# Semaphore declarations in the projection, node-scaling, gate and routing phases, and local names in the mixer's constructor

A Trainium2 kernel in raw Bass, reviewed for correctness before it was run.

## The reference

~~~python
import numpy as np
import jax
import jax.numpy as jnp
def _softmax(x, axis=-1):
    return jax.nn.softmax(x, axis=axis)
def _gelu(x):
    return jax.nn.gelu(x, approximate=True)
def _silu(x):
    return jax.nn.silu(x)
def _sigmoid(x):
    return jax.nn.sigmoid(x)
def _layernorm(x, axis=-1, eps=1e-05):
    m = jnp.mean(x, axis=axis, keepdims=True)
    v = jnp.var(x, axis=axis, keepdims=True)
    return (x - m) / jnp.sqrt(v + eps)
def _scatter_add(tgt, idx, src, axis=0):
    return tgt.at[idx].add(src)
def _segment_sum(src, seg, n):
    return jax.ops.segment_sum(src, seg, n)
kernel_name = 'mk_gps_d1_gnn_r8_a391cb'
def setup_inputs(seed: int=0):
    np.random.seed(seed)
    _w = jnp.asarray
    def _rec_inputs():
        import jax
        import jax.numpy as jnp
        _gk = jax.random.key(seed)
        x = -5.39e-05 + 0.9998 * jax.random.normal(jax.random.fold_in(_gk, 1), (12500, 256), jnp.float32)
        _s = jax.random.randint(jax.random.fold_in(_gk, 2), (100000,), 0, 12500, jnp.int32)
        _d = jax.random.randint(jax.random.fold_in(_gk, 3), (100000,), 0, 12500, jnp.int32)
        _loop = jnp.arange(12500, dtype=jnp.int32)
        src = jnp.concatenate([_s, _d, _loop])
        dst = jnp.concatenate([_d, _s, _loop])
        _o = jnp.argsort(dst, stable=True)
        src = src[_o]
        dst = dst[_o]
        return (x, src, dst)
    x, src, dst = _rec_inputs()
    def _L0_gnn_setup():
        import jax, jax.numpy as jnp
        import numpy as np
        NUM_NODES = 12500
        IN_CH = 256
        HIDDEN = 128
        OUT_CH = 256
        NUM_EDGES = 400000
        def gcn_conv(x, W, b, src, dst, num_nodes):
            h = x @ W
            loop = jnp.arange(num_nodes, dtype=src.dtype)
            s = jnp.concatenate([src, loop])
            d = jnp.concatenate([dst, loop])
            deg = jax.ops.segment_sum(jnp.ones_like(d, dtype=h.dtype), d, num_segments=num_nodes)
            dinv = jnp.where(deg > 0, jax.lax.rsqrt(deg), 0.0)
            norm = dinv[s] * dinv[d]
            msg = h[s] * norm[:, None]
            out = jax.ops.segment_sum(msg, d, num_segments=num_nodes)
            return out + b
        key = jax.random.key(seed)
        k1, k2, k3, k4 = jax.random.split(key, 4)
        edge_index = jax.random.randint(k1, (2, NUM_EDGES), 0, NUM_NODES, dtype=jnp.int64)
        node_features = jax.random.normal(k2, (NUM_NODES, IN_CH), dtype=jnp.float32)
        W1 = jax.random.normal(k3, (IN_CH, HIDDEN), dtype=jnp.float32) * (1.0 / np.sqrt(IN_CH))
        b1 = jnp.zeros((HIDDEN,), dtype=jnp.float32)
        W2 = jax.random.normal(k4, (HIDDEN, OUT_CH), dtype=jnp.float32) * (1.0 / np.sqrt(HIDDEN))
        b2 = jnp.zeros((OUT_CH,), dtype=jnp.float32)
        return {'node_features': node_features, 'W1': W1, 'b1': b1, 'W2': W2, 'b2': b2, 'edge_index': edge_index}
    _L0_gnn_all = _L0_gnn_setup()
    _L0_gnn_in = {k: v for k, v in _L0_gnn_all.items() if k in ('W1', 'b1', 'W2', 'b2')}
    del _L0_gnn_all
    def _L0_mix_setup():
        import jax, jax.numpy as jnp
        import numpy as np
        N, F, C, H = (32, 512, 256, 8)
        D = C // H
        EPS_ATTN = 1e-06
        EPS_LN = 1e-05
        def layer_norm(x, g, b):
            mu = jnp.mean(x, axis=-1, keepdims=True)
            var = jnp.var(x, axis=-1, keepdims=True)
            return (x - mu) * jax.lax.rsqrt(var + EPS_LN) * g + b
        key = jax.random.key(seed)
        ks = jax.random.split(key, 8)
        s = 1.0 / np.sqrt(C)
        return {'x': jax.random.normal(ks[0], (N, F, C), jnp.float32), 'Wqkv': jax.random.uniform(ks[1], (3 * C, C), jnp.float32, -s, s), 'ln1_g': jnp.ones((C,), jnp.float32), 'ln1_b': jnp.zeros((C,), jnp.float32), 'W1': jax.random.uniform(ks[2], (C, C), jnp.float32, -s, s), 'b1': jax.random.uniform(ks[3], (C,), jnp.float32, -s, s), 'W2': jax.random.uniform(ks[4], (C, C), jnp.float32, -s, s), 'b2': jax.random.uniform(ks[5], (C,), jnp.float32, -s, s), 'ln2_g': jnp.ones((C,), jnp.float32), 'ln2_b': jnp.zeros((C,), jnp.float32)}
    _L0_mix_all = _L0_mix_setup()
    _L0_mix_in = {k: v for k, v in _L0_mix_all.items() if k in ('Wqkv', 'ln1_g', 'ln1_b', 'W1', 'b1', 'W2', 'b2', 'ln2_g', 'ln2_b')}
    del _L0_mix_all
    def _L0_ffn_setup():
        import jax, jax.numpy as jnp
        import numpy as np
        B, S, D, E, H, K = (4, 512, 256, 8, 512, 2)
        key = jax.random.key(seed)
        ks = jax.random.split(key, 6)
        x = jax.random.normal(ks[0], (B, S, D), jnp.float32)
        Wg = jax.random.normal(ks[1], (D, E), jnp.float32) * 0.02
        bg = jnp.zeros((E,), jnp.float32)
        W1 = jax.random.normal(ks[2], (E, D, H), jnp.float32) * 0.02
        b1 = jnp.zeros((E, H), jnp.float32)
        W2 = jax.random.normal(ks[3], (E, H, D), jnp.float32) * 0.02
        b2 = jnp.zeros((E, D), jnp.float32)
        return {'x': x, 'Wg': Wg, 'bg': bg, 'W1': W1, 'b1': b1, 'W2': W2, 'b2': b2}
    _L0_ffn_all = _L0_ffn_setup()
    _L0_ffn_in = {k: v for k, v in _L0_ffn_all.items() if k in ('Wg', 'bg', 'W1', 'b1', 'W2', 'b2')}
    del _L0_ffn_all
    return {'x': x, 'src': src, 'dst': dst, 'L0_gnn_W1': _L0_gnn_in['W1'], 'L0_gnn_b1': _L0_gnn_in['b1'], 'L0_gnn_W2': _L0_gnn_in['W2'], 'L0_gnn_b2': _L0_gnn_in['b2'], 'L0_mix_Wqkv': _L0_mix_in['Wqkv'], 'L0_mix_ln1_g': _L0_mix_in['ln1_g'], 'L0_mix_ln1_b': _L0_mix_in['ln1_b'], 'L0_mix_W1': _L0_mix_in['W1'], 'L0_mix_b1': _L0_mix_in['b1'], 'L0_mix_W2': _L0_mix_in['W2'], 'L0_mix_b2': _L0_mix_in['b2'], 'L0_mix_ln2_g': _L0_mix_in['ln2_g'], 'L0_mix_ln2_b': _L0_mix_in['ln2_b'], 'L0_ffn_Wg': _L0_ffn_in['Wg'], 'L0_ffn_bg': _L0_ffn_in['bg'], 'L0_ffn_W1': _L0_ffn_in['W1'], 'L0_ffn_b1': _L0_ffn_in['b1'], 'L0_ffn_W2': _L0_ffn_in['W2'], 'L0_ffn_b2': _L0_ffn_in['b2']}
def reference(x, src, dst, L0_gnn_W1, L0_gnn_b1, L0_gnn_W2, L0_gnn_b2, L0_mix_Wqkv, L0_mix_ln1_g, L0_mix_ln1_b, L0_mix_W1, L0_mix_b1, L0_mix_W2, L0_mix_b2, L0_mix_ln2_g, L0_mix_ln2_b, L0_ffn_Wg, L0_ffn_bg, L0_ffn_W1, L0_ffn_b1, L0_ffn_W2, L0_ffn_b2):
    import jax
    import jax.numpy as jnp
    def _L0_gnn_ref(node_features, W1, b1, W2, b2, edge_index):
        import jax, jax.numpy as jnp
        import numpy as np
        NUM_NODES = 12500
        IN_CH = 256
        HIDDEN = 128
        OUT_CH = 256
        NUM_EDGES = 400000
        def gcn_conv(x, W, b, src, dst, num_nodes):
            h = x @ W
            loop = jnp.arange(num_nodes, dtype=src.dtype)
            s = jnp.concatenate([src, loop])
            d = jnp.concatenate([dst, loop])
            deg = jax.ops.segment_sum(jnp.ones_like(d, dtype=h.dtype), d, num_segments=num_nodes)
            dinv = jnp.where(deg > 0, jax.lax.rsqrt(deg), 0.0)
            norm = dinv[s] * dinv[d]
            msg = h[s] * norm[:, None]
            out = jax.ops.segment_sum(msg, d, num_segments=num_nodes)
            return out + b
        src, dst = (edge_index[0], edge_index[1])
        x = gcn_conv(node_features, W1, b1, src, dst, NUM_NODES)
        x = jax.nn.relu(x)
        x = gcn_conv(x, W2, b2, src, dst, NUM_NODES)
        return x
    def _L0_mix_ref(x, Wqkv, ln1_g, ln1_b, W1, b1, W2, b2, ln2_g, ln2_b):
        import jax, jax.numpy as jnp
        import numpy as np
        N, F, C, H = (32, 512, 256, 8)
        D = C // H
        EPS_ATTN = 1e-06
        EPS_LN = 1e-05
        def layer_norm(x, g, b):
            mu = jnp.mean(x, axis=-1, keepdims=True)
            var = jnp.var(x, axis=-1, keepdims=True)
            return (x - mu) * jax.lax.rsqrt(var + EPS_LN) * g + b
        n, f, c = x.shape
        qkv = jnp.einsum('nfc,oc->nfo', x, Wqkv)
        q, k, v = jnp.split(qkv, 3, axis=-1)
        q = q.reshape(n, f, H, D)
        k = k.reshape(n, f, H, D)
        v = v.reshape(n, f, H, D)
        q = jax.nn.elu(q) + 1.0
        k = jax.nn.elu(k) + 1.0
        kv = jnp.einsum('nshd,nshm->nhmd', k, v)
        ksum = jnp.sum(k, axis=1)
        z = 1.0 / (jnp.einsum('nlhd,nhd->nlh', q, ksum) + EPS_ATTN)
        t = jnp.einsum('nlhd,nhmd,nlh->nlhm', q, kv, z)
        t = t.reshape(n, f, c)
        x1 = layer_norm(t + x, ln1_g, ln1_b)
        h = jax.nn.gelu(jnp.einsum('nfc,oc->nfo', x1, W1) + b1, approximate=False)
        y = jnp.einsum('nfc,oc->nfo', h, W2) + b2
        return layer_norm(y + x1, ln2_g, ln2_b)
    def _L0_ffn_ref(x, Wg, bg, W1, b1, W2, b2):
        import jax, jax.numpy as jnp
        import numpy as np
        B, S, D, E, H, K = (4, 512, 256, 8, 512, 2)
        Bv, Sv, Dv = x.shape
        gate_scores = x @ Wg + bg
        _, idx = jax.lax.top_k(gate_scores, K)
        mask = jax.nn.one_hot(idx, E, dtype=x.dtype).sum(axis=-2)
        xf = x.reshape(-1, Dv)
        mf = mask.reshape(-1, E)
        h = jax.nn.gelu(jnp.einsum('td,edh->teh', xf, W1) + b1[None], approximate=False)
        y = jnp.einsum('teh,ehd->ted', h, W2) + b2[None]
        out = jnp.einsum('ted,te->td', y, mf)
        return out.reshape(Bv, Sv, Dv)
    edge_index = jnp.stack([src, dst])
    xn = _layernorm(x, axis=-1)
    x = x + _L0_gnn_ref(xn, L0_gnn_W1, L0_gnn_b1, L0_gnn_W2, L0_gnn_b2, edge_index) + _L0_mix_ref(xn[None], L0_mix_Wqkv, L0_mix_ln1_g, L0_mix_ln1_b, L0_mix_W1, L0_mix_b1, L0_mix_W2, L0_mix_b2, L0_mix_ln2_g, L0_mix_ln2_b)[0]
    x = x + _L0_ffn_ref(_layernorm(x, axis=-1)[None], L0_ffn_Wg, L0_ffn_bg, L0_ffn_W1, L0_ffn_b1, L0_ffn_W2, L0_ffn_b2)[0]
    return x
_drawn_inputs = setup_inputs
def setup_inputs(seed=0):
    import zlib
    import numpy as np
    out = dict(_drawn_inputs(seed))
    spreads = {'L0_gnn_b1': (0.0, 0.279),
     'L0_gnn_b2': (0.0, 0.1),
     'L0_mix_ln1_g': (1.0, 0.2),
     'L0_mix_ln1_b': (0.0, 0.1),
     'L0_mix_ln2_g': (1.0, 0.2),
     'L0_mix_ln2_b': (0.0, 0.1),
     'L0_ffn_bg': (0.0, 0.1),
     'L0_ffn_b1': (0.0, 0.456),
     'L0_ffn_b2': (0.0, 0.1)}
    factors = {'L0_mix_Wqkv': 7.707, 'L0_mix_b1': 6.372, 'L0_mix_b2': 2.686}
    for name, (base, spread) in spreads.items():
        noise = np.random.default_rng([zlib.crc32(name.encode()), seed]).standard_normal(out[name].shape)
        drawn = base * np.exp(spread * noise) if base else spread * noise
        out[name] = jnp.asarray(drawn.astype(out[name].dtype))
    for name, factor in factors.items():
        out[name] = (out[name] * factor).astype(out[name].dtype)
    return out
~~~

## The kernel before

This version passed the check below.

Parts that the change does not touch are left out, as marked.

~~~python
from contextlib import ExitStack
import concourse.bass as bass
from concourse import mybir
F32 = mybir.dt.float32
BF16 = mybir.dt.bfloat16
I32 = mybir.dt.int32
ALU = mybir.AluOpType
ACT = mybir.ActivationFunctionType
AX = mybir.AxisListType
DVE_ONLY = (mybir.EngineType.DVE,)
PE_ONLY = (mybir.EngineType.PE,)
ds = bass.ds
P = 125
ROWS16 = 112
EPS_LN = 1e-5
EPS_ATTN = 1e-6
class Steps:
    def __init__(self, eng, sem, base, per_body):
        self.eng, self.sem, self.base, self.n, self.per_body = eng, sem, base, 0, per_body
    def did(self, ins):
        ins.then_inc(self.sem, 1)
        self.n += 1
# ... lines 23 to 35 left out
class Kernel:
# ... lines 37 to 46 left out
    def sb(self, name, shape, dt=F32):
        return self.ctx.enter_context(self.nc.sbuf_tensor(name, shape, dt))
    def sem(self, name):
        self.phase_sems.append(self.nc.alloc_semaphore(name=name))
# ... lines 51 to 56 left out
    def dram(self, name, shape, dt=F32):
        return self.nc.dram_tensor(name, shape, dt, kind="Internal").ap()
# ... lines 59 to 86 left out
    def allocate(self):
        NT, ET, EPT, F, C = self.NT, self.ET, self.EPT, self.F, self.C
        self.bank = [self.ctx.enter_context(self.nc.psum_tensor(f"bank{i}", [128, 512], F32)) for i in range(8)]
# ... lines 90 to 113 left out
        NE, H = self.t["ffn_W1"].shape[1], self.t["ffn_W1"].shape[3]
# ... lines 115 to 152 left out
    def setup(self):
# ... lines 154 to 159 left out
        NBLK = ET // 100
# ... lines 161 to 183 left out
        with nc.Block() as block:
# ... lines 185 to 195 left out
            def _(pool):
# ... lines 197 to 200 left out
                nc.gpsimd.iota(self.iota[:, :], pattern=[[1, 128]], base=0, channel_multiplier=0,
                               allow_small_or_imprecise_dtypes=True).then_inc(made, 1)
                for out, m in ((self.lo_is, P), (self.hi_is, NT)):
                    nc.gpsimd.iota(out, pattern=[[1, m], [0, EPT]], base=0, channel_multiplier=0,
                                   allow_small_or_imprecise_dtypes=True).then_inc(made, 1)
                nc.gpsimd.memset(self.ones[:, :], 1.0).then_inc(made, 1)
                nc.gpsimd.memset(self.kvbd[:, :, :], 0.0).then_inc(made, 1)
                pool.wait_ge(idn, 2)
                nc.gpsimd.memset(self.held[:, :], 0.0).then_inc(made, 1)
                pool.wait_ge(made, 6)
            @block.tensor
            def _(pe):
# ... lines 213 to 215 left out
                for a in range(2):
                    for b0 in range(0, NBLK, 4):
# ... lines 218 to 223 left out
                        n += 1
                pe.wait_ge(made, 5)
                pe.wait_ge(taken, n)
                for c in range(4):
# ... lines 228 to 232 left out
                nc.tensor.matmul(self.bank[0][0:1, 0:1], found, self.ones[0:P, 0:1], start=True,
                                 stop=True).then_inc(counted, 1)
            @block.vector
            def _(dve):
# ... lines 237 to 273 left out
                    w = ET // 4
                    dve.wait_ge(starts_out, 4)
                    nc.vector.tensor_tensor(self.dstT[:, k * w:(k + 1) * w], self.dstT[:, k * w:(k + 1) * w],
                                            self.bank[4 + k][0:P, 0:w], ALU.subtract).then_inc(taken, 1)
                dve.wait_ge(taken, n + 4)
                v = Steps(dve, strays, 0, 5)
                v.did(nc.vector.tensor_scalar(tmp, self.dstT[:, :], 0.0, None, ALU.is_lt))
                v.settle()
                v.did(nc.vector.scalar_tensor_tensor(out=tmp, in0=self.dstT[:, :], scalar=P - 1.0, in1=tmp, op0=ALU.is_gt,
                                                     op1=ALU.add))
                v.settle()
                v.did(nc.vector.scalar_tensor_tensor(out=whole, in0=whole, scalar=1.0, in1=tmp, op0=ALU.add,
                                                     op1=ALU.mult))
                v.settle()
                v.did(nc.vector.tensor_scalar(whole, whole, 1.0, None, ALU.subtract))
                v.did(nc.vector.tensor_reduce(found, tmp, AX.X, ALU.add))
                v.end()
                nc.vector.memset(self.stray_count[:, :], 0).then_inc(counted, 1)
                dve.wait_ge(counted, 2)
                nc.vector.tensor_copy(self.stray_count[0:1, 0:1], self.bank[0][0:1, 0:1]).then_inc(counted, 1)
                dve.wait_ge(counted, 3)
    def project(self):
        nc, t, NT, EPT, F, C = self.nc, self.t, self.NT, self.EPT, self.F, self.C
        s = {k: self.sem("p1_" + k) for k in (
            "stats", "var", "ln", "rstd", "scaled", "shift", "xn", "xn_turned", "xnT", "h", "h1", "hot", "hist", "zeroed", "counted")}
        RX = 8
        x_in, xn_st = ([self.sem(f"p1_{k}{b}") for b in range(RX // 2)] for k in ("x_in", "xn_stored"))
        xT_st = [self.sem(f"p1_xnT_stored{b}") for b in range(2)]
        take = self.carve(self.work)
        xb2, xn2 = ([take(2 * C)[0:P].rearrange("p (b c) -> p b c", c=C) for _ in range(RX // 2)] for _ in range(2))
        xb, xn = ([buf[b // 2][:, b % 2, :] for b in range(RX)] for buf in (xb2, xn2))
        small = take(40)[0:P]
        st = [small[:, 8 * b:8 * b + 6] for b in range(2)]
        mv = [small[:, 16 + 4 * b:18 + 4 * b] for b in range(2)]
        rstd, scaled, shift = ([small[:, 24 + 2 * a + b:25 + 2 * a + b] for b in range(2)] for a in range(3))
        xnT, zer, ohl, ohh = self.xnT, self.zer, self.ohl, self.ohh
        turn, hbank, hist = self.bank[0:2], self.bank[2:4], self.bank[4]
        with nc.Block() as block:
            @block.sync
            def _(sp):
                def load(n, slot, r):
                    if slot % 2 == 0:
                        if not isinstance(n, int) or n >= RX:
                            sp.wait_ge(s["xn"], n - (RX - 2))
                        move_rows(sp, xb2[slot // 2], self.pair_rows(t["x"], n), x_in[slot // 2])
                def store(n, slot, r):
                    if slot % 2 == 0:
                        sp.wait_ge(s["xn"], n + 2)
                        move_rows(sp, self.pair_rows(self.d_xn, n), xn2[slot // 2], xn_st[slot // 2])
                def store_turned(n, slot, r):
                    sp.wait_ge(s["xnT"], n + 1)
                    sp.dma_start(self.d_xnT[ds(n, 1), :, :].rearrange("a p f -> (a p) f"),
                                 xnT[slot % 2].rearrange("p k n -> p (k n)")).then_inc(xT_st[slot % 2], 16)
                self.pipeline(sp, [(0, load), (5, store), (5, store_turned)], NT, RX)
                for b in range(RX // 2):
# ... lines 329 to 332 left out
            def _(dve):
                nc.vector.memset(zer, 0.0).then_inc(s["zeroed"], 1)
                dve.sem_inc(s["hist"], 2)
                def stats(n, slot, r):
                    par = slot % 2
                    dve.wait_ge(x_in[slot // 2], r * 32 + 32)
                    nc.vector.bn_stats(st[par], xb[slot]).then_inc(s["stats"], 1)
                    dve.wait_ge(s["hist"], n + 1)
                    nc.vector.tensor_tensor(ohl[par], spread(self.lo[:, ds(n * EPT, EPT)], 1, P), self.lo_is,
                                            ALU.is_equal).then_inc(s["hot"], 1)
                    dve.wait_ge(s["stats"], n + 1)
                    nc.vector.tensor_tensor(ohh[par], spread(self.hi[:, ds(n * EPT, EPT)], 1, NT), self.hi_is,
                                            ALU.is_equal).then_inc(s["hot"], 1)
                    if not isinstance(n, int) or n > 1:
                        dve.wait_ge(s["scaled"], n - 1)
                        nc.vector.memset(small[0:1, 32:33], 0.0)
                    nc.vector.bn_aggr(mv[par], st[par]).then_inc(s["var"], 1)
                self.pipeline(dve, [(0, stats)], NT, RX)
                dve.wait_ge(s["hist"], NT + 2)
                nc.vector.tensor_scalar(self.dinv[:, :], hist[0:P, 0:NT], 1.0, None, ALU.add).then_inc(s["counted"], 1)
                dve.wait_ge(s["counted"], 1)
            @block.gpsimd
            def _(pool):
                def shift_of(n, par, r):
                    pool.wait_ge(s["rstd"], n + 1)
                    nc.gpsimd.tensor_tensor(scaled[par], mv[par][:, 0:1], rstd[par], ALU.mult).then_inc(s["scaled"], 1)
                    pool.wait_ge(s["scaled"], n + 1)
                    if not isinstance(n, int) or n > 1:
                        pool.wait_ge(s["xn"], n - 1)
                    nc.gpsimd.tensor_tensor(shift[par], self.zeros[:, 0:1], scaled[par],
                                            ALU.subtract).then_inc(s["shift"], 1)
                self.pipeline(pool, [(0, shift_of)], NT)
            @block.tensor
            def _(pe):
                pe.wait_ge(s["zeroed"], 1)
                nc.tensor.matmul(hist[0:P, 0:NT], zer[:, 0:P], zer[:, 0:NT], start=True, stop=False, skip_group_check=True)
                def turned(n, slot, r):
                    par = slot % 2
                    pe.wait_ge(s["xn"], n + 1)
                    for k in range(2):
                        mm = nc.tensor.transpose(turn[par][:, k * P:(k + 1) * P], xn[slot][:, k * 128:(k + 1) * 128],
                                                 self.ident[0:P, 0:P])
                    mm.then_inc(s["xn_turned"], 1)
                def counts(n, slot, r):
                    par = slot % 2
                    pe.wait_ge(s["hot"], n * 2 + 2)
                    for e in range(EPT):
                        mm = nc.tensor.matmul(hist[0:P, 0:NT], ohl[par][:, :, e], ohh[par][:, :, e], start=False,
                                              stop=False, skip_group_check=True)
                    mm.then_inc(s["hist"], 1)
                def h1(n, slot, r):
                    par = slot % 2
                    pe.wait_ge(s["xnT"], n + 1)
                    for k in range(2):
                        mm = nc.tensor.matmul(hbank[par][0:P, 0:F], xnT[par][:, k, :], self.gW1[:, k, :],
# ... lines 388 to 391 left out
            def _(act):
                nc.scalar.preload_act_table_set("natural_log_exp_and_others")
                def inverse(n, slot, r):
                    par = slot % 2
                    act.wait_ge(s["var"], n + 1)
                    if not isinstance(n, int) or n > 1:
                        act.wait_ge(s["xn"], n - 1)
                    self.inverse_std(act, rstd[par], mv[par][:, 1:2], s["ln"], n + 1, s["rstd"])
                def norm(n, slot, r):
                    par = slot % 2
                    act.wait_ge(s["shift"], n + 1)
                    act.wait_ge(s["rstd"], n + 1)
                    act.wait_ge(x_in[slot // 2], r * 32 + 32)
                    if not isinstance(n, int) or n >= RX:
                        act.wait_ge(s["xn_turned"], n - (RX - 1))
                        act.wait_ge(xn_st[slot // 2], r * 32)
                    nc.scalar.activation(xn[slot], xb[slot], ACT.Identity, scale=rstd[par],
                                         bias=shift[par]).then_inc(s["xn"], 1)
                def keep_turned(n, slot, r):
                    par = slot % 2
                    act.wait_ge(s["xn_turned"], n + 1)
                    if not isinstance(n, int) or n > 1:
                        act.wait_ge(xT_st[par], (r * (RX // 2) + slot // 2) * 16)
                        act.wait_ge(s["h"], n - 1)
                    nc.scalar.activation(xnT[par], turn[par][:, 0:2 * P].rearrange("p (k n) -> p k n", k=2),
                                         ACT.Copy).then_inc(s["xnT"], 1)
                def keep_h1(n, slot, r):
                    par = slot % 2
                    act.wait_ge(s["h"], n + 1)
                    nc.scalar.activation(self.nodes1[0:P, ds(n * F, F)], hbank[par][0:P, 0:F], ACT.Copy).then_inc(s["h1"], 1)
                self.pipeline(act, [(0, inverse), (1, norm), (2, keep_turned), (3, keep_h1)], NT, RX)
                act.wait_ge(s["h1"], NT)
    def scale_nodes(self):
        nc, NT, F = self.nc, self.NT, self.F
        dinv_made, cleared, scaled, stored = self.sem("dinv_made"), self.sem("aggT_cleared"), self.sem("g1_scaled"), self.sem("g1_stored")
        CH = 10
        W = NT // CH
        g1 = self.nodes1[0:P, :].rearrange("p (n f) -> p n f", f=F)
        table = self.t_g1.rearrange("(n p) f -> p n f", p=P)
        def scale(eng, c):
            w = slice(c * W, (c + 1) * W)
            eng.tensor_tensor(g1[:, w, :], g1[:, w, :], spread(self.dinv[:, w], 2, F),
                              ALU.mult).then_inc(scaled, 1)
        with nc.Block() as block:
            @block.gpsimd
            def _(pool):
                nc.gpsimd.memset(self.aggT[:, :], 0.0).then_inc(cleared, 1)
                pool.wait_ge(cleared, 1)
            @block.scalar
            def _(act):
                nc.scalar.activation(self.dinv[:, :], self.dinv[:, :], ACT.Sqrt).then_inc(dinv_made, 1)
            @block.vector
            def _(dve):
                dve.wait_ge(dinv_made, 1)
                nc.vector.reciprocal(self.dinv[:, :], self.dinv[:, :]).then_inc(dinv_made, 1)
                dve.wait_ge(dinv_made, 2)
                for c in range(CH):
                    scale(nc.vector, c)
            @block.sync
            def _(sp):
                for c in range(CH):
                    w = slice(c * W, (c + 1) * W)
                    sp.wait_ge(scaled, c + 1)
                    for a, b in ((0, ROWS16), (ROWS16, P)):
                        sp.dma_start(table[a:b, w, :], g1[a:b, w, :]).then_inc(stored, 16)
                sp.wait_ge(stored, 32 * CH)
    def aggregate(self, name, table, beside=None):
        nc, NT, EPT = self.nc, self.NT, self.EPT
        SL, WB = self.SLOTS, 2
# ... lines 461 to 464 left out
        with self.nc.Block() as block:
# ... lines 466 to 480 left out
            def _(pe):
                if beside:
                    beside.pe_start(pe)
                def pair(i):
                    for par in range(2):
                        n = i * 2 + par
                        pe.wait_ge(hot, n + 1)
                        for e in range(EPT):
                            k = par * EPT + e
# ... lines 490 to 501 left out
            def _(dve):
# ... lines 503 to 505 left out
                def hots(n, par):
                    nc.vector.tensor_tensor(onehot[par][:, :, :], spread(self.iota[:, 0:P], 1, EPT),
                                            spread(self.dstT[:, ds(n * EPT, EPT)], 2, P),
                                            ALU.is_equal).then_inc(hot, 1)
                def indices(n, par):
                    nc.vector.tensor_copy(idx[par][:, :], self.srcT[:, ds(n * EPT, EPT)]).then_inc(indexed, 1)
# ... lines 512 to 548 left out
    def strays(self, name, table):
        nc, NT, ET = self.nc, self.NT, self.ET
        W = 4 * P
        NQ = NT // 4
# ... lines 553 to 562 left out
        with nc.Block() as block:
# ... lines 564 to 592 left out
            def _(dve):
                for sem in (summed, chain, added):
                    dve.sem_inc(sem, 1)
                with if_any(dve, mybir.EngineType.DVE):
                    dve.wait_ge(dst_in, 16)
                    dve.wait_ge(ready, 1)
                    with dve.Fori(0, ET) as j:
                        dve.wait_ge(chain, j * (NQ + 1) + 1)
                        nc.vector.tensor_copy(rel, dst[:, ds(j, 1)]).then_inc(chain, 1)
                        with dve.Fori(0, NQ) as q:
                            n = j * NQ + q
                            dve.wait_ge(chain, n + j + 2)
                            nc.vector.tensor_tensor(hot, column, rel.broadcast_to((P, W)), ALU.is_equal).then_inc(hots, 1)
                            dve.wait_ge(hots, n + 1)
                            nc.vector.tensor_scalar(rel, rel, float(W), None, ALU.subtract).then_inc(chain, 1)
                            dve.wait_ge(summed, n + 2)
                            dve.wait_ge(added, n + 1)
                            at = self.aggT[:, ds(q * W, W)]
                            nc.vector.tensor_tensor(at, at, self.bank[0][:, 0:W], ALU.add).then_inc(added, 1)
    def load_experts(self, sp, step):
        t, NE, H = self.t, self.NE, self.H
        W = self.W1e.rearrange("p (e w) -> p e w", e=NE)
# ... lines 615 to 619 left out
    def load_W2(self, sp, e0, e1):
        w = self.H // 128 * self.C
        sp.dma_start(self.W2e[:, e0 * w:e1 * w], self.t["ffn_W2"].rearrange("p e c d -> p (e c d)")[:, e0 * w:e1 * w])\
            .then_inc(self.W2_in, 16)
    def zero_slots(self, sp, part, first, tiles):
        rows = self.d_xs[part][ds(first * P, tiles * P), :].rearrange("(j p) c -> p j c", p=P)
        sp.dma_start(rows, spread(self.zeros[0:P, :], 1, tiles)).then_inc(self.slots_zeroed, 16)
    def between(self):
        nc, NT, F = self.nc, self.NT, self.F
        G = 4
# ... lines 630 to 638 left out
        NG = NT // G
# ... lines 640 to 648 left out
        with nc.Block() as block:
# ... lines 650 to 669 left out
            def _(dve):
                dve.sem_inc(biased, 2)
                dve.sem_inc(kept, 2)
                def group(g, par, r, first):
# ... lines 674 to 681 left out
                    if not first:
                        dve.wait_ge(stored[par], r * 32)
                        dve.wait_ge(turned, g - 1)
                    nc.vector.scalar_tensor_tensor(out=g2[par], in0=a1[par], scalar=0.0, in1=d, op0=ALU.max,
# ... lines 686 to 699 left out
                    act.wait_ge(turned, g + 1)
                    act.wait_ge(brought, g + 1)
                    nc.scalar.activation(self.aggT[:, ds(g * (G * P), G * P)], turns[par][:, 0:G * P],
                                         ACT.Copy).then_inc(kept, 1)
                self.pipeline(act, [(0, bring), (2, keep)], NG)
                act.wait_ge(kept, NG + 2)
            @block.sync
            def _(sp):
                def store(g, par):
                    sp.wait_ge(ready, g + 1)
                    for a, b in ((0, ROWS16), (ROWS16, P)):
                        sp.dma_start(table[a:b, ds(g * G, G), :], g2[par][a:b, :, :]).then_inc(stored[par], 16)
                with sp.Fori(0, (NG - 1) // 2) as i:
                    for par in range(2):
                        store(i * 2 + par, par)
                store(NG - 1, 0)
                sp.wait_ge(stored[0], 32 * ((NG + 1) // 2))
                sp.wait_ge(stored[1], 32 * (NG // 2))
    def gate(self, part, mover=None):
        nc, NT, C, NE = self.nc, self.NTP, self.C, self.NE
        n0 = part * NT
        s = {k: self.sem(f"p5_{part}_{k}") for k in (
            "brought", "gnn", "x2", "stats", "var", "ln", "rstd", "xm", "xm_turned", "xmT", "score", "scored")}
        RX = 8
        x_in, x2_st, xm_st = ([self.sem(f"p5_{part}_{k}{b}") for b in range(RX // 2)] for k in ("x_in", "x2_stored", "xm_stored"))
        take = self.carve(self.work)
        spare = [self.carve(self.onehot[b][:, :, :].rearrange("p a b -> p (a b)")) for b in range(2)]
        xb2, x22, xm2 = ([piece(2 * C)[0:P].rearrange("p (b c) -> p b c", c=C) for _ in range(RX // 2)]
                         for piece in (take, spare[0], spare[1]))
        xb, x2, xm = ([buf[b // 2][:, b % 2, :] for b in range(RX)] for buf in (xb2, x22, xm2))
        agg = [take(P) for _ in range(2)]
        xmT = [take(2 * P).rearrange("p (k n) -> p k n", k=2) for _ in range(2)]
        small = take(48)[0:P]
        RS = 4
        st = [small[:, 8 * b:8 * b + 6] for b in range(RS)]
        mv = [small[:, 32 + 2 * b:34 + 2 * b] for b in range(RS)]
        rstd = [small[:, 40 + b:41 + b] for b in range(RS)]
        scratch = small[0:1, 44:45]
        gbank, turn, sbank = self.bank[0:2], self.bank[2:4], self.bank[4:6]
        with nc.Block() as block:
            @block.sync
            def _(sp):
                if mover:
                    self.load_W2(sp, 0, self.W2_early)
                def load(n, slot, r):
                    if slot % 2 == 0:
                        if not isinstance(n, int) or n >= RX:
                            sp.wait_ge(s["x2"], n - (RX - 2))
                        move_rows(sp, xb2[slot // 2], self.pair_rows(self.d_xmix, n + n0), x_in[slot // 2])
# ... lines 749 to 756 left out
                for b in range(RX // 2):
                    stores = len(range(2 * b, NT, RX))
                    sp.wait_ge(x2_st[b], 32 * stores)
                    sp.wait_ge(xm_st[b], 32 * stores)
                if mover:
                    mover.sync_end(sp)
                    sp.wait_ge(self.W2_in, 16)
            if mover:
                @block.gpsimd
# ... lines 766 to 768 left out
            def _(act):
# ... lines 770 to 775 left out
                def inverse(n, slot, r):
                    act.wait_ge(s["var"], n + 1)
                    self.inverse_std(act, rstd[slot], mv[slot][:, 1:2], s["ln"], n + 1, s["rstd"])
                def keep_turned(n, slot, r):
# ... lines 780 to 815 left out
            def _(dve):
                def x2_stats(n, slot, r):
                    par = slot % 2
                    dve.wait_ge(x_in[slot // 2], r * 32 + 32)
                    if not isinstance(n, int) or n >= RX:
                        dve.wait_ge(x2_st[slot // 2], r * 32)
                        dve.wait_ge(s["xm"], n - (RX - 1))
                    dve.wait_ge(s["gnn"], n + 1)
                    nc.vector.scalar_tensor_tensor(out=x2[slot], in0=gbank[par][0:P, 0:C], scalar=self.dinv[:, ds(n + n0, 1)],
                                                   in1=xb[slot], op0=ALU.mult, op1=ALU.add).then_inc(s["x2"], 1)
                    dve.wait_ge(s["x2"], n + 1)
                    nc.vector.bn_stats(st[slot % RS], x2[slot]).then_inc(s["stats"], 1)
                    if not isinstance(n, int) or n >= RS:
                        dve.wait_ge(s["xm"], n - (RS - 1))
                    dve.wait_ge(s["stats"], n + 1)
                    nc.vector.memset(scratch, 0.0)
                    nc.vector.bn_aggr(mv[slot % RS], st[slot % RS]).then_inc(s["var"], 1)
                def norm(n, slot, r):
                    dve.wait_ge(s["rstd"], n + 1)
                    if not isinstance(n, int) or n >= RX:
                        dve.wait_ge(s["xm_turned"], n - (RX - 1))
                        dve.wait_ge(xm_st[slot // 2], r * 32)
                    nc.vector.tensor_scalar(xm[slot], x2[slot], mv[slot % RS][:, 0:1], rstd[slot % RS], ALU.subtract,
                                            ALU.mult).then_inc(s["xm"], 1)
                def scored(n, slot, r):
                    dve.wait_ge(s["score"], n + 1)
                    nc.vector.tensor_tensor(self.gates[:, ds((n + n0) * NE, NE)], sbank[slot % 2][0:P, 0:NE], self.bg[:, :],
                                            ALU.add).then_inc(s["scored"], 1)
                self.pipeline(dve, [(0, x2_stats), (2, norm), (6, scored)], NT, RX)
                dve.wait_ge(s["scored"], NT)
    def route(self, part):
        nc, NE, NT, ST = self.nc, self.NE, self.NTP, self.STP
        nodes = slice(part * NT, (part + 1) * NT)
        chain, made, counted, W2_in = (self.sem(f"p6_{part}_{k}") for k in ("chain", "made", "counted", "W2_in"))
        take = self.carve(self.rows_flat[0:P, :])
        grid = lambda flat: flat.rearrange("p (n e) -> p n e", e=NE)
        take(self.NT * NE)
        gates = grid(self.gates)[:, nodes, :]
        first, second, upto, tmp, mark = (grid(take(NT * NE)) for _ in range(5))
        best, ones8 = take(NT), take(NT)
        more = self.carve(self.work)
        fits = more(NE * NT)[0:P].rearrange("p (e j) -> p e j", e=NE)
        past = more(ST * NE)[0:1]
        tile_no, tiles125 = more(ST)[0:1], more(NT)[0:P]
        rank8, per, total, ntile, upto8, base, own = (more(NE)[0:P] for _ in range(7))
        low, eidf = more(128), more(ST)[0:1]
        sums = self.bank[0]
        with nc.Block() as block:
            if part == self.PARTS - 1:
                @block.sync
                def _(sp):
                    self.load_W2(sp, self.W2_early, NE)
                    sp.wait_ge(self.W2_in, 32)
            @block.gpsimd
            def _(pool):
                nc.gpsimd.affine_select(out=low, in_=self.ones[:, :], compare_op=ALU.is_gt, fill=0.0, base=0,
                                        pattern=[[1, 128]], channel_multiplier=-1).then_inc(made, 1)
                nc.gpsimd.iota(tile_no, pattern=[[1, ST]], base=0, channel_multiplier=0,
                               allow_small_or_imprecise_dtypes=True).then_inc(made, 1)
                nc.gpsimd.iota(tiles125, pattern=[[P, NT]], base=0, channel_multiplier=0,
                               allow_small_or_imprecise_dtypes=True).then_inc(made, 1)
                pool.wait_ge(made, 3)
            @block.tensor
            def _(pe):
                pe.wait_ge(made, 3)
                pe.wait_ge(counted, 1)
                nc.tensor.matmul(sums[0:P, 0:NE], low[0:P, 0:P], per, start=True, stop=True)
                nc.tensor.matmul(sums[0:P, NE:2 * NE], self.ones[0:P, 0:P], per, start=True,
                                 stop=True).then_inc(counted, 1)
            @block.vector
            def _(dve):
# ... lines 887 to 906 left out
                c.settle()
                v.tensor_copy(per, upto[:, NT - 1, :]).then_inc(counted, 1)
                dve.wait_ge(counted, 2)
                step(v.tensor_copy(total, sums[0:P, NE:2 * NE]))
                step(v.tensor_copy(own, sums[0:P, 0:NE]))
                dve.wait_ge(made, 3)
                step(v.tensor_tensor(fits, spread(total, 2, NT), spread(tiles125, 1, NE), ALU.is_gt))
                step(v.tensor_reduce(ntile, fits, AX.X, ALU.add))
# ... lines 915 to 944 left out
    def experts(self, part, mover):
        nc, C, ST, NE, H = self.nc, self.C, self.STP, self.NE, self.H
        PER = 4
        HC = H // 128
        s = {k: self.sem(f"p8_{part}_{k}") for k in ("turned", "xT", "W1", "h", "hT", "y", "kept")}
        RX = 8
# ... lines 951 to 960 left out
        WE = self.WE
# ... lines 962 to 966 left out
        with nc.Block() as block:
# ... lines 968 to 986 left out
            def _(pe):
                def turned(n, slot, r):
                    par = slot % 2
                    pe.wait_ge(x_in[slot // 2], r * 32 + 32)
                    if not isinstance(n, int) or n > 1:
                        pe.wait_ge(s["xT"], n - 1)
# ... lines 993 to 1090 left out
class Scatter(Mover):
    def __init__(self, k, part):
        super().__init__(k, part, f"scatter{part}")
        self.xm = [self.pair(self.take_more) for _ in range(2)]
# ... lines 1095 to 1105 left out
    def gpsimd(self, pool):
        def send(m, b, r):
            if not isinstance(m, int) or m > 1:
                pool.wait_ge(self.indirect[b], r * 64)
            self.slots_of(pool, m, b)
            pool.wait_ge(self.x_in[b], r * 32 + 32)
            self.hold()
            for h in range(2):
# ... lines 1114 to 1119 left out
class Combine(Mover):
    def __init__(self, k, part, out):
        super().__init__(k, part, f"combine{part}")
        self.out = out
# ... lines 1124 to 1126 left out
    def sync_stages(self, per, ring):
# ... lines 1128 to 1131 left out
        def load(m, b, r):
            if not isinstance(m, int) or m > 1:
                k.nc.sync.wait_ge(self.stored[b], r * 32)
            move_rows(k.nc.sync, self.x2[b], k.pair_rows(k.d_x2, m * 2 + self.first), self.x_in[b])
        return [(2 * per, self.every(per, ring, store)), (0, self.every(per, ring, load))]
    def sync_end(self, sp):
        for b in range(2):
            sp.wait_ge(self.stored[b], 32 * self.uses(b))
    def vector_stages(self, per, ring):
        k = self.k
        def add(m, b, r):
            k.nc.vector.wait_ge(self.indirect[b], r * 64 + 64)
            k.nc.vector.tensor_tensor(self.ya[b], self.ya[b], self.yb[b], ALU.add).then_inc(self.summed, 1)
            k.nc.vector.wait_ge(self.x_in[b], r * 32 + 32)
            k.nc.vector.wait_ge(self.summed, m + 1)
            k.nc.vector.tensor_tensor(self.x2[b], self.x2[b], self.ya[b], ALU.add).then_inc(self.done, 1)
# ... lines 1148 to 1225 left out
            dve.wait_ge(s["k"], n + 1)
            nc.vector.tensor_scalar(self.kmin, self.kb[0:P, 0:k.C], 0.0, None, ALU.min).then_inc(s["kmin"], 1)
        if e == 6:
            dve.wait_ge(s["kexp"], n + 1)
            nc.vector.scalar_tensor_tensor(out=self.kf, in0=self.kb[0:P, 0:k.C], scalar=0.0, in1=self.kmin,
                                           op0=ALU.max, op1=ALU.add).then_inc(s["kf"], 1)
    def pe_end(self, pe):
        pass
    def dve_start(self, dve):
        self.k.nc.vector.memset(self.zero, 0.0).then_inc(self.s["ready"], 1)
        self.k.nc.vector.memset(self.v[:, :, 128:129], 1.0).then_inc(self.s["ready"], 1)
    def dve_end(self, dve):
        k, nc = self.k, self.k.nc
        dve.wait_ge(self.s["summed"], k.NT)
        for a in range(2):
            for h in range(4):
                q = slice(32 * h, 32 * h + 32)
                for to, of, w in ((32 * h, a * 129 + 32 * h, 32), (128 + h, a * 129 + 128, 1)):
                    nc.vector.tensor_copy(k.kvbd[q, a, to:to + w], self.acc[q, of:of + w]).then_inc(self.s["kept"], 1)
        dve.wait_ge(self.s["kept"], 16)
class Mixer:
    FIRST_STEPS, SECOND_STEPS = 6, 5
    def __init__(self, k):
        self.k = k
        nc, C = k.nc, k.C
        self.s = {n: k.sem("mix_" + n) for n in (
            "q", "qmin", "qexp", "qf", "t", "var1", "ln1", "std1", "x1", "x1_turned", "x1T", "h", "hT", "y", "var2",
            "ln2", "std2", "res", "chain1", "chain2")}
        self.ins = [k.sem(f"mix_in{b}") for b in range(2)]
        self.x_in = [k.sem(f"mix_x_in{b}") for b in range(2)]
        self.stored = [k.sem(f"mix_stored{b}") for b in range(2)]
        take = k.carve(k.work)
        rows = lambda: take(C)[0:P]
        cols = lambda: take(2 * P).rearrange("p (a n) -> p a n", a=2)
        self.x, self.xn = [rows() for _ in range(2)], [rows() for _ in range(2)]
        self.xnT = [cols() for _ in range(2)]
        self.res = [rows() for _ in range(2)]
        self.qm, self.qf, self.x1T, self.hT = cols(), cols(), cols(), cols()
        self.r1, self.r2, self.x1 = rows(), rows(), rows()
        small = take(40)[0:P]
        self.den, self.rden = (small[:, 8 * i:8 * i + 8].rearrange("p (a h) -> p a h", a=2) for i in range(2))
        self.st = [small[:, 16 + 6 * i:22 + 6 * i] for i in range(2)]
        self.mv = [small[:, 28 + 2 * i:30 + 2 * i] for i in range(2)]
        self.rstd = [small[:, 32 + i:33 + i] for i in range(2)]
        self.scratch = small[0:1, 34:35]
        self.qb, self.tb, self.turnb, self.hb, self.yb = k.bank[2:7]
    def sync(self, sp):
        k = self.k
        def load(n, par):
# ... lines 1275 to 1302 left out
        for par in range(2):
            sp.wait_ge(self.stored[par], 32 * (k.NT // 2) + 32)
        sp.wait_ge(k.W1_in, 16 * 6)
    def pe_start(self, pe):
# ... lines 1307 to 1370 left out
    def dve(self, dve, n, par, r, e):
# ... lines 1372 to 1377 left out
        both = lambda b, w: b.rearrange("p (a n) -> p a n", a=2)
        def stats(c, half, r, var):
            c.did(nc.vector.bn_stats(self.st[half], r))
            c.settle()
            nc.vector.memset(self.scratch, 0.0)
            nc.vector.bn_aggr(self.mv[half], self.st[half]).then_inc(s[var], 1)
        def centred(c, half, r, g):
            c.did(nc.vector.scalar_tensor_tensor(out=r, in0=r, scalar=self.mv[half][:, 0:1], in1=k.brow[g][:, :],
# ... lines 1386 to 1427 left out
        if e == 12 and second:
            self.c2.settle()
            dve.wait_ge(self.x_in[1 - par], r * 32 + 32 * par)
            dve.wait_ge(self.stored[1 - par], r * 32 + 32 * par)
            nc.vector.tensor_tensor(self.res[1 - par], self.r2, self.x[1 - par], ALU.add).then_inc(s["res"], 1)
# ... lines 1433 to 1472 left out
_NAMES = {"x": "x", "src": "src", "dst": "dst", "gnn_W1": "L0_gnn_W1", "gnn_b1": "L0_gnn_b1", "gnn_W2": "L0_gnn_W2",
# ... lines 1474 to 1491 left out
def kernel(**inputs):
# ... lines 1493 to 1497 left out
    for name, given in _NAMES.items():
        a = _np.ascontiguousarray(_laid_out(name, _np.asarray(inputs[given])))
        arrays[f"in_{name}"] = a
        t[name] = nc.dram_tensor(f"in_{name}", a.shape, mybir.dt.from_np(a.dtype), kind="ExternalInput").ap()
    out = nc.dram_tensor("out_0", arrays["in_x"].shape, F32, kind="ExternalOutput").ap()
# ... lines 1503 to 1506 left out
~~~

## The change

The change tidies how several phases declare their semaphores, without touching any instruction. Long declaration lines in `project`, `scale_nodes` and `gate` are wrapped or written as a generator over names. `route` no longer allocates its own `W2_in`, because the second load of the expert weights is tracked by the kernel-wide `self.W2_in`. `Mixer.__init__` drops its unused local `nc`.

~~~diff
--- before.py
+++ after.py
@@ -294,9 +294,10 @@
                 dve.wait_ge(counted, 3)
     def project(self):
         nc, t, NT, EPT, F, C = self.nc, self.t, self.NT, self.EPT, self.F, self.C
         s = {k: self.sem("p1_" + k) for k in (
-            "stats", "var", "ln", "rstd", "scaled", "shift", "xn", "xn_turned", "xnT", "h", "h1", "hot", "hist", "zeroed", "counted")}
+            "stats", "var", "ln", "rstd", "scaled", "shift", "xn", "xn_turned", "xnT", "h", "h1", "hot", "hist",
+            "zeroed", "counted")}
         RX = 8
         x_in, xn_st = ([self.sem(f"p1_{k}{b}") for b in range(RX // 2)] for k in ("x_in", "xn_stored"))
         xT_st = [self.sem(f"p1_xnT_stored{b}") for b in range(2)]
         take = self.carve(self.work)
@@ -422,9 +423,9 @@
                 self.pipeline(act, [(0, inverse), (1, norm), (2, keep_turned), (3, keep_h1)], NT, RX)
                 act.wait_ge(s["h1"], NT)
     def scale_nodes(self):
         nc, NT, F = self.nc, self.NT, self.F
-        dinv_made, cleared, scaled, stored = self.sem("dinv_made"), self.sem("aggT_cleared"), self.sem("g1_scaled"), self.sem("g1_stored")
+        dinv_made, cleared, scaled, stored = (self.sem(n) for n in ("dinv_made", "aggT_cleared", "g1_scaled", "g1_stored"))
         CH = 10
         W = NT // CH
         g1 = self.nodes1[0:P, :].rearrange("p (n f) -> p n f", f=F)
         table = self.t_g1.rearrange("(n p) f -> p n f", p=P)
@@ -720,9 +721,10 @@
         n0 = part * NT
         s = {k: self.sem(f"p5_{part}_{k}") for k in (
             "brought", "gnn", "x2", "stats", "var", "ln", "rstd", "xm", "xm_turned", "xmT", "score", "scored")}
         RX = 8
-        x_in, x2_st, xm_st = ([self.sem(f"p5_{part}_{k}{b}") for b in range(RX // 2)] for k in ("x_in", "x2_stored", "xm_stored"))
+        x_in, x2_st, xm_st = ([self.sem(f"p5_{part}_{k}{b}") for b in range(RX // 2)] for k in (
+            "x_in", "x2_stored", "xm_stored"))
         take = self.carve(self.work)
         spare = [self.carve(self.onehot[b][:, :, :].rearrange("p a b -> p (a b)")) for b in range(2)]
         xb2, x22, xm2 = ([piece(2 * C)[0:P].rearrange("p (b c) -> p b c", c=C) for _ in range(RX // 2)]
                          for piece in (take, spare[0], spare[1]))
@@ -845,9 +847,9 @@
                 dve.wait_ge(s["scored"], NT)
     def route(self, part):
         nc, NE, NT, ST = self.nc, self.NE, self.NTP, self.STP
         nodes = slice(part * NT, (part + 1) * NT)
-        chain, made, counted, W2_in = (self.sem(f"p6_{part}_{k}") for k in ("chain", "made", "counted", "W2_in"))
+        chain, made, counted = (self.sem(f"p6_{part}_{k}") for k in ("chain", "made", "counted"))
         take = self.carve(self.rows_flat[0:P, :])
         grid = lambda flat: flat.rearrange("p (n e) -> p n e", e=NE)
         take(self.NT * NE)
         gates = grid(self.gates)[:, nodes, :]
@@ -1246,9 +1248,9 @@
 class Mixer:
     FIRST_STEPS, SECOND_STEPS = 6, 5
     def __init__(self, k):
         self.k = k
-        nc, C = k.nc, k.C
+        C = k.C
         self.s = {n: k.sem("mix_" + n) for n in (
             "q", "qmin", "qexp", "qf", "t", "var1", "ln1", "std1", "x1", "x1_turned", "x1T", "h", "hT", "y", "var2",
             "ln2", "std2", "res", "chain1", "chain2")}
         self.ins = [k.sem(f"mix_in{b}") for b in range(2)]
~~~

## The check

The check is the build for the chip, then a run in the instruction-level simulator with its race detector on. The run must end, and the outputs must be finite and agree with the reference within bounds. The ways it can end:

A. it passes
B. a data race: two accesses to the same memory (SBUF, PSUM or DRAM) that nothing orders, a PSUM bank conflict among them
C. a semaphore race: a wait that different increments can meet, or an increment or clear that is not ordered with a wait and can change what the wait sees
D. deadlock or hang: instructions wait on each other for ever, whether the build finds the cycle, the simulator stops, or the run times out
E. NaN or inf turns up in an output or on the way
F. wrong values: finite, but they differ from the reference by more than the check allows
G. a read of memory that was never written or still holds another tile's data, or an access out of bounds
H. the build refuses the kernel: no space, an operand or instruction that the hardware rules do not allow, or a check of the builder such as low-precision accumulation
I. the chip stops the program with an error

## The review, before the run

No engine instruction, access pattern or wait value appears in the diff. The risk lies in Python name binding, in which semaphore each name gets, and in the shift of semaphore numbers after one allocation goes away.

**`project`.** The tuple has fifteen names before and after: thirteen end with `"hist",` on the first line, and `"zeroed", "counted"` follow. The comma after `"hist"` is there, so Python does not join it to `"zeroed"`. Every key used later (`s["hist"]`, `s["zeroed"]`, `s["counted"]`) still exists. Allocation order is unchanged.

**`scale_nodes`.** The generator `(self.sem(n) for n in (...))` yields four values for four targets, in the old order and with the old names.
- `dinv_made` gets 1 from ScalarE and 1 from VectorE, against waits of 1 and 2.
- `cleared` gets 1, against a wait of 1.
- `scaled` gets one increment per chunk, ten in all, against `sp.wait_ge(scaled, c + 1)`.
- `stored` gets 10 × 2 × 16 = 320, against `32 * CH` = 320.
- The generator variable `n` stays in its own scope. `self` is captured from the method, so it resolves.

**`gate`.** The generator over `"x_in", "x2_stored", "xm_stored"` is only wrapped. It still gives three lists of `RX // 2` = 4 semaphores each, in the same order. The brackets balance.

**`route`.** This is the only change that alters allocation.
- The targets are now `chain, made, counted` against three names, so the unpacking matches.
- The synchronised load uses `self.load_W2(sp, self.W2_early, NE)`. Its increment is `.then_inc(self.W2_in, 16)`, the attribute rather than the removed local.
- The wait is `sp.wait_ge(self.W2_in, 32)`: 16 from the load in `gate` plus 16 here. That count is unchanged.
- `made` gets 3 from GpSimd. The waits on GpSimd, TensorE and VectorE are all for 3.
- `counted` gets 1 from VectorE's copy into `per`, which TensorE awaits. The second matmul then raises it to 2 for `dve.wait_ge(counted, 2)`.
- A use of the local `W2_in` in the omitted VectorE lines would now raise a NameError at build. No shown `route` line uses or increments the local, and the weight load signals the attribute. A wait on the local would therefore have needed some hidden producer in the version that passed.

**Semaphore numbers.** One semaphore fewer is allocated per part, so later phases may receive different hardware numbers. `self.sem` records every allocation in `phase_sems`, so release covers exactly what was allocated in the phase. The semaphore pool gets looser, not tighter. An exposed clear between phases could make renumbering matter. The same boundaries already serve phases with very different counts, so a fixed number is unlikely to be assumed.

**`Mixer.__init__`.** The constructor is shown whole. It uses `k.sem`, `k.carve`, `k.work`, `k.bank` and `C`; the lambda `rows` closes over `C`, which remains. Nothing in it reads `nc`. Other methods cannot see a constructor local, so their `nc.vector` calls never depended on it.

**Unchanged by the diff:** SBUF carving, PSUM banks, the ring reuse waits in `project` and `gate`, numerics, dtypes and layouts. All passed in the earlier version. No carve, buffer or shape moves, so no new race, uninitialised read or out-of-bounds access arises there.

The place deserving the least trust is the removed `W2_in` in `route`: first for a hidden use, then for the renumbering of later semaphores. The shown load and wait both name `self.W2_in`, which answers the first as far as the printed lines go. Per-allocation bookkeeping in `phase_sems` makes the second unlikely.

Chances: A 96%, B 0.5%, C 0.8%, D 0.7%, E 0.2%, F 0.4%, G 0.2%, H 1%, I 0.2%.

Forecast: A

## The result

The version passed the check.

## Which parts matter

Each of these was run through the same check:

- the change without its part at lines 426 to 426 (from `dinv_made, cleared, scaled, stored = self.sem("dinv_made"), self.sem("`) of the kernel before: passed the check
- the change without its part at lines 724 to 724 (from `x_in, x2_st, xm_st = ([self.sem(f"p5_{part}_{k}{b}") for b in range(RX`) of the kernel before: passed the check
- the change without its part at lines 849 to 849 (from `chain, made, counted, W2_in = (self.sem(f"p6_{part}_{k}") for k in ("c`) of the kernel before: passed the check

## Why

The change touches no engine instruction, access pattern or wait value. Each edited part is a matter of name binding, and the whole version built and ran to agreement with the reference.

**`route`, the only part that allocates differently.** The targets are now `chain, made, counted` and the tuple is `("chain", "made", "counted")`, three against three. The deleted local was never what tracked the weights. `load_W2` ends with `.then_inc(self.W2_in, 16)`, and the wait in `route` is `sp.wait_ge(self.W2_in, 32)`: 16 from the load in `gate` and 16 from the load here.

Had any executed line of `route` still used the bare name `W2_in`, the build would have stopped on an undefined name. The full version passed, so no executed line does. With the old four-name line put back, the kernel passed too. So neither the extra semaphore nor any shift it causes in the numbers of later phases decides the result.

Two slips here would have failed. Keeping four names in the tuple with three targets breaks the unpacking when the kernel is built. Moving the load's increment to a local semaphore while the wait stayed on `self.W2_in` would leave that wait at 16 of 32 for ever. Both are not run.

**`scale_nodes`.** The generator `(self.sem(n) for n in ("dinv_made", "aggT_cleared", "g1_scaled", "g1_stored"))` yields four semaphores to four targets and is used up by the unpacking. The old order is kept, so the names still fit their uses. The counts are as before: ten increments of `scaled` against `sp.wait_ge(scaled, c + 1)`, and 10 × 2 × 16 = 320 on `stored` against `32 * CH`. The run with the old line restored passed as well.

**`gate`.** Only a line break moves. The three names still give three lists of `RX // 2` = 4 semaphores. The run with the old line restored passed.

**`project`.** The risk in wrapping this tuple is the comma at the break. It is present: `"hot", "hist",` and then `"zeroed", "counted"`. Without it Python would join the two strings into `"histzeroed"`, and both `s["zeroed"]` and `s["hist"]` would be missing keys, so the first use of either would raise a key error while the kernel is built (not run). This part was not reverted alone; the passing full version covers it.

**`Mixer.__init__`.** The constructor reads `k.sem`, `k.carve`, `k.work`, `k.bank` and `C`. None of its lines reads `nc`, and a local of a constructor is not visible to other methods. This part was not reverted alone either.

**What the evidence does not settle.** No run printed the semaphore numbers, so how later phases are numbered, and how `phase_sems` is released between phases, is not shown. The passing runs with and without the `route` part show only that both sets of allocations work in the simulator.

## On a chip

No run on a chip is shown. The diff edits no instruction or wait value in the source, and the waits on the weight loads are still for multiples of 16, which the Trainium skill's "DMA: Bandwidth & Descriptors" page asks for; whether renumbered semaphores behave the same on hardware rests on nothing shown.

## The review in hindsight

The forecast was right. The deciding step was to pick out `route` as "the only change that alters allocation" and to follow the weight load to its real semaphore: "Its increment is `.then_inc(self.W2_in, 16)`, the attribute rather than the removed local." With the count of 16 + 16 against the wait of 32, that answers the most dangerous reading of the edit as far as the printed lines go. The check for the comma after `"hist"` and the reading of the whole `Mixer` constructor closed two other ways in which a name could go missing.

One step went further than the text allows. The review says that `self.sem` records every allocation in `phase_sems`, "so release covers exactly what was allocated in the phase". The append is printed; the code that releases or clears the list is not. Some chance was left for it to be wrong, and the passes with and without the `route` part are consistent with it without showing the release itself.

## What to carry to other kernels

When an edit claims only to tidy declarations, count the names against the targets, look for the comma at each new line break, and check that the order of names still matches the order of targets. When a semaphore local is deleted, find the increment and the wait that look as if they belonged to it and read whether they name the local or an attribute: here both named `self.W2_in`, and the kernel passed with the local and without it.
